# A change to a kernel

A Trainium2 kernel in raw Bass. Each change is traced through the code before it is run; then its result is given, and at the end why.

## The inputs

From the reference program:

~~~python
kernel_name = 'mk_flamingo_gated_d4_seqx_r8_7a48c4'
~~~

The reference program's inputs, by name, type and shape:

~~~text
x: float32 [8, 128, 128]
ctx_1024: float32 [8, 77, 128]
mask_Bx1xS2_ik0: int32 [8, 1, 77]
mask_Bx1xSxS2_ik1: int32 [8, 1, 128, 77]
g_xattn: float32 [4]
g_ffn: float32 [4]
L0_xattn_Wu: float32 [128, 32]
L0_xattn_Wv: float32 [128, 32]
L0_ffn_gate_w: float32 [8, 128]
L0_ffn_wg: float32 [8, 128, 176]
L0_ffn_wu: float32 [8, 128, 176]
L0_ffn_wd: float32 [8, 176, 128]
L0_ffn_swg: float32 [128, 352]
L0_ffn_swu: float32 [128, 352]
L0_ffn_swd: float32 [352, 128]
L1_xattn_Wq: float32 [128, 128]
L1_xattn_bq: float32 [128]
L1_ffn_ln_g: float32 [128]
L1_ffn_ln_b: float32 [128]
L1_ffn_router_w: float32 [128, 8]
L1_ffn_up_W: float32 [8, 128, 512]
L1_ffn_up_b: float32 [8, 512]
L1_ffn_down_W: float32 [8, 512, 128]
L1_ffn_down_b: float32 [8, 128]
L1_ffn_spec0_W: float32 [2, 512, 512]
L1_ffn_spec0_b: float32 [2, 512]
L1_ffn_ln0_g: float32 [2, 512]
L1_ffn_ln0_b: float32 [2, 512]
L1_ffn_spec1a_W: float32 [2, 512, 256]
L1_ffn_spec1a_b: float32 [2, 256]
L1_ffn_spec1b_W: float32 [2, 256, 512]
L1_ffn_spec1b_b: float32 [2, 512]
L1_ffn_ln1_g: float32 [2, 512]
L1_ffn_ln1_b: float32 [2, 512]
L1_ffn_spec2_W: float32 [2, 512, 512]
L1_ffn_spec2_b: float32 [2, 512]
L2_xattn_W: float32 [128, 256]
L2_xattn_b: float32 [128]
L2_ffn_w_gate: float32 [352, 128]
L2_ffn_w_up: float32 [352, 128]
L2_ffn_w_down: float32 [128, 352]
L3_xattn_Wq: float32 [8, 8]
L3_xattn_Wk: float32 [8, 8]
L3_xattn_Wv: float32 [8, 8]
L3_xattn_Wo: float32 [128, 128]
L3_xattn_bo: float32 [128]
L3_ffn_router_w: float32 [128, 8]
L3_ffn_router_b: float32 [8]
L3_ffn_w1: float32 [8, 128, 512]
L3_ffn_b1: float32 [8, 512]
L3_ffn_w2: float32 [8, 512, 128]
L3_ffn_b2: float32 [8, 128]
~~~

## The kernel

This version passes the check below. Parts that the changes do not touch are left out, as marked.

~~~python
import numpy as np
import concourse.bass as bass
from concourse import mybir
from contextlib import ExitStack
B, S, D = 8, 128, 128
T = B * S
KC = 77
NH, DK = 16, 8
R0 = 32
E = 8
HALF = 512
TH = HALF // S
I0 = 176
F1, F2 = 512, 256
F3 = 512
I2 = 352
QB = 16
EPS = 1e-5
MASKED = -1.0e30
# ... lines 20 to 22 left out
RING = (0, 1, 2, 3, 6, 7)
# ... lines 24 to 32 left out
    at = dict(raw=0)
    def area(unit, kind, base, cols, rows=128):
        raw = at["raw"] if at["raw"] + cols <= RAWCOLS else 0
        at["raw"] = raw + cols
        areas.append(dict(unit=unit, kind=kind, base=base, cols=cols, rows=rows, raw=raw, n=len(areas)))
# ... lines 38 to 57 left out
        unit = {0: 0, 1: E0P, 3: E0P + E}[layer] + e
        return dict(kind=kind, layer=layer, e=e, h=h, i=i, unit=unit, **more)
    def strips(unit, kinds=None):
# ... lines 61 to 71 left out
    before = {0: strips(0) + strips(1), 1: strips(E0P), 3: strips(E0P + E) + strips(E0P + E + 1)}
# ... lines 73 to 81 left out
        first = [piece("wgt", layer, e, k, 0) for k in range(2)] if e == 0 and h == 0 else []
# ... lines 83 to 138 left out
    for layer in (0, 1, 3):
# ... lines 140 to 179 left out
def program(nc, a, out):
    fp32, fp32r = mybir.dt.float32, mybir.dt.float32r
    bf16, i32, u32 = mybir.dt.bfloat16, mybir.dt.int32, mybir.dt.uint32
    ALU, ACT, AX = mybir.AluOpType, mybir.ActivationFunctionType, mybir.AxisListType
    BEFORE, ORDER, READERS, SLOT_FREE, AREAS = plan()
    NRING = len(RING)
# ... lines 186 to 189 left out
        u, kind = r["unit"], r["kind"]
# ... lines 191 to 198 left out
        layer, e = (1, u - E0P) if u < E0P + E else (3, u - E0P - E)
# ... lines 200 to 218 left out
    with ctx:
        def sb(name, shape, dt=fp32):
            return ctx.enter_context(nc.sbuf_tensor(name, shape, dt))
        def sem(name):
            return ctx.enter_context(nc.semaphore(name))
        X = sb("X", [128, B, D])
        XN = sb("XN", [128, B, D])
        XT = sb("XT", [128, T])
        XTh = sb("XTh", [128, T], fp32r)
# ... lines 228 to 230 left out
        CT = sb("CT", [128, B * KC])
        V1 = sb("V1", [KC, B, NH * (DK + 1)])
        RAW = sb("RAW", [128, RAWCOLS])
# ... lines 234 to 243 left out
        G = sb("G", [128, 4, HALF])
        turned_at = nc.sbuf_base
        SN = sb("SN", [128, 2, 4 * HALF])
        XM = nc.alloc_sbuf_tensor_at("XM", [128, B, D], fp32, offset=turned_at)
# ... lines 248 to 253 left out
        ATT = over("ATT", 0, [128, 8 * HALF])
        ATT3 = over("ATT3", 1, [128, 8 * HALF])
        ATT2 = over("ATT2", 2, [128, 8 * HALF])
        QT = ATT[:, 0:T]
# ... lines 258 to 260 left out
        ON = ATT2[:, 2048:3072]
        TMP = ATT3[:, 0:D]
# ... lines 263 to 266 left out
        CSB = ATT2[:, 0:T]
        QA = ATT[:, 0:T]
        QC = ATT[:, 1024:2048]
# ... lines 270 to 276 stand in the diff
        ones = sb("ones", [1, 128])
# ... lines 278 to 284 left out
        GW0 = sb("GW0", [128, E])
        WQ1 = sb("WQ1", [128, D])
        BQ1 = sb("BQ1", [128, 1])
# ... lines 288 to 293 left out
        ROW = over("ROW", 3, [33, 4 * F1])
        ROWr = sb("ROWr", [33, 4 * F1], fp32r)
        DB1 = sb("DB1", [128, E])
        W2A = sb("W2A", [128, 2 * D])
        B2A = sb("B2A", [1, D])
        W2R = sb("W2R", [128, 3, 3, D])
        W2S = [sb("W2S0", [128, I2]), sb("W2S1", [128, I2])]
        W2Q = over("W2Q", 3, [128, 2 * I2 + 3 * D])
# ... lines 302 to 309 left out
        MI = nc.alloc_sbuf_tensor_at("MI", [128, B * KC], i32, offset=hidden_at + hidden_bytes + 4 * 2752)
        MB1 = sb("MB1", [128, B * KC], bf16)
        MB3 = nc.alloc_sbuf_tensor_at("MB3", [128, B * KC], bf16, offset=ctx_at + 4 * 10 * B * E)
        ANY = sb("ANY", [128, B])
        CS = sb("CS", [128, B])
        ST = sb("ST", [128, B, 6])
        MV = sb("MV", [128, B, 2])
        VE = sb("VE", [128, B])
        RSTD = sb("RSTD", [128, B])
        MHALF = sb("MHALF", [128, B])
        MX = sb("MX", [128, NH])
        RC = sb("RC", [128, NH])
# ... lines 322 to 324 left out
        YW = nc.alloc_sbuf_tensor_at("YW", [128, T], fp32, offset=ctx_at)
        RM = sb("RM", [128, 4, B])
# ... lines 327 to 333 stand in the diff
        pool_const, pool_step = sem("pool_const"), sem("pool_step")
# ... lines 335 to 341 stand in the diff
        a0_pt, a0_ptc, a0_o = sem("a0_pt"), sem("a0_ptc"), sem("a0_o")
        q_full, q_ready = sem("q_full"), sem("q_ready")
        v1_ready, k3_full, k3_ready, v3_full, v3_ready = (sem("v1_ready"), sem("k3_full"), sem("k3_ready"),
# ... lines 345 to 348 left out
        ont_full, ont_ready, wo_full = sem("ont_full"), sem("ont_ready"), sem("wo_full")
        max_done = sem("max_done")
        csb_ready, a2_full = sem("csb_ready"), sem("a2_full")
# ... lines 352 to 354 left out
        y0_full, y0_copied, y_turned = sem("y0_full"), sem("y0_copied"), sem("y_turned")
        y_added, x_done = sem("y_added"), sem("x_done")
        act_high = sem("act_high")
        ring_full, act_freed, dve_freed = sem("ring_full"), sem("act_freed"), sem("dve_freed")
        split_done, down_full, down_free = sem("split_done"), sem("down_full"), sem("down_free")
        tvar_ready, trstd_ready, norm_done = sem("tvar_ready"), sem("trstd_ready"), sem("norm_done")
        wq_ready, wq_full, wq_copied, xq_ready = sem("wq_ready"), sem("wq_full"), sem("wq_copied"), sem("xq_ready")
# ... lines 362 to 368 stand in the diff
        def unit_used(eng, unit):
            if unit < E0P:
                eng.wait_ge(y0_full, 2)
# ... lines 372 to 374 left out
        def reader(j):
            name, n = READERS[j]
            return {"act": act_freed, "dve": dve_freed, "split": split_done}[name], n
# ... lines 378 to 388 stand in the diff
            (LG1[:, 0:8], a["L1_ln0_g_cols"]), (LG1[:, 8:16], a["L1_ln1_g_cols"]),
            (LB1[:, 0:8], a["L1_ln0_b_cols"]), (LB1[:, 8:16], a["L1_ln1_b_cols"]),
            (DB1[:, :], a["L1_down_b_T"]), (B2A[:, :], a["L2_b_row"]),
            (WQK[:, :], a["L3_WqkvT_heads"]), (WO3[:, :], a["L3_Wo_T"]), (BO3[:, :], a["L3_bo_row"]),
# ... lines 393 to 401 stand in the diff
                k = min(128, I2 - 128 * c)
                LAYER2.append((W2R[0:k, m, c, :], a[name][128 * c:128 * c + k, :]))
        LAYER2.append((W2R[:, 2, :, :].rearrange("p c k -> p (c k)")[:, 0:I2], a["L2_ffn_w_down"]))
        SMALL_IN = 16 * len(SMALL)
        block = ctx.enter_context(nc.Block())
        @block.sync
        def _(sp):
# ... lines 409 to 412 left out
            for r in AREAS:
                if r["after_strip"]:
                    sp.wait_ge(lo_done, r["after_strip"])
                for c, n, src in area_loads(r):
                    dst = RAW[0:r["rows"], r["raw"] + c:r["raw"] + c + n]
# ... lines 418 to 426 stand in the diff
                                 a["mask_Bx1xSxS2_ik1"].rearrange("b o q k -> q (b o) k")).then_inc(mask3_in, 16)
            for h in range(2):
                sp.wait_ge(x_done, h + 1)
# ... lines 430 to 433 left out
        def _(pool):
            steps = [0]
            def step(ins):
                steps[0] += 1
                ins.then_inc(pool_step, 1)
                pool.wait_ge(pool_step, steps[0])
# ... lines 440 to 450 left out
            g.memset(MHALF[:, :], -0.5).then_inc(pool_const, 1)
            for e in range(E):
                last = g.memset(REV[:, :, e:e + 1], float(E - e))
# ... lines 454 to 461 stand in the diff
                hi, lo = weights(r, s["c0"], s["c1"])
                g.tensor_tensor(lo, RAW[0:r["rows"], r["raw"] + s["c0"]:r["raw"] + s["c1"]], hi.bitcast(fp32),
                                ALU.subtract).then_inc(lo_done, 1)
            def mixture(layer):
                for s in ORDER[layer]:
                    if s["kind"] == "split":
                        low_part(s)
                    elif s["kind"] in ("spec0", "spec1b"):
                        i = TH * s["h"] + s["i"]
                        pool.wait_ge(tvar_ready, s["norm"])
                        g.tensor_tensor(RSTD[:, i:i + 1], VE[:, i:i + 1], MHALF[:, 0:1], ALU.pow).then_inc(trstd_ready, 1)
                    elif s["kind"] == "down" and s["i"] == 3 and s["e"] > 0:
                        d = s["down"]
                        pool.wait_ge(down_free, d)
                        y = XT[:, s["h"] * HALF:(s["h"] + 1) * HALF]
                        if s["add"] > 1:
                            pool.wait_ge(y_added, s["add"] - 1)
                        g.tensor_tensor(y, y, YW[:, (d % 2) * HALF:(d % 2 + 1) * HALF], ALU.add).then_inc(y_added, 1)
            def prepare(layer):
                for s in BEFORE[layer]:
                    low_part(s)
# ... lines 483 to 493 left out
            step(g.memset(PICK[:, :], 0.0))
            for k in range(3):
# ... lines 496 to 501 stand in the diff
                          CTX[:, :, :].rearrange("k b (h d) -> k b h d", h=NH)).then_inc(v1_ready, 1)
# ... lines 503 to 518 left out
            mixture(3)
# ... lines 520 to 540 stand in the diff
                    if kind in ("split", "quantise", "down", "down0", "spec0", "spec1b"):
# ... lines 542 to 589 left out
            def attention(first, scale):
                g0 = first * NG
                for i in range(B * NG + EVAC_LAG):
# ... lines 593 to 597 left out
                    if i < B * NG:
                        act.wait_ge(sub_done, g + 1)
# ... lines 600 to 606 stand in the diff
                copy(CT[:, i * 4 * KC:(i + 1) * 4 * KC], PS[4 + i][:, 0:4 * KC]).then_inc(ct_ready, 1)
            turned(0)
# ... lines 609 to 625 left out
            mixture(0, 0)
            for i in range(2):
# ... lines 628 to 669 stand in the diff
                copy(ONT[:, i * HALF:(i + 1) * HALF], PS[i][:, :]).then_inc(ont_ready, 1)
            turned(7, split=True)
            mixture(2, 3)
        @block.vector
        def _(dve):
            v = nc.vector
            steps = [0]
            def step(ins):
                steps[0] += 1
                ins.then_inc(dve_step, 1)
            def settle():
                dve.wait_ge(dve_step, steps[0])
            def now(ins):
                step(ins)
# ... lines 684 to 704 stand in the diff
                r = s["area"]
                if s["strip"] == r["first"]:
# ... lines 707 to 711 left out
            def prepare(layer):
                for s in BEFORE[layer]:
                    high_part(s)
# ... lines 715 to 764 left out
            def mixture(n, layer):
# ... lines 766 to 794 left out
                for s in ORDER[layer]:
# ... lines 796 to 832 left out
                    elif kind in ("spec0", "spec1b"):
                        tile_stats(s)
                        late = [s]
                        if i == TH - 1:
                            for m in ready:
                                tile_scale(m)
                            ready, late = [s], []
                    elif kind == "down" and i == 3:
                        owed.append(s)
                    for m in ready:
# ... lines 843 to 856 stand in the diff
                    return PS[g % 3][:, 0:GH * KC].rearrange("p (h k) -> p h k", h=GH)
# ... lines 858 to 888 left out
                for i in range(B * NG + WEIGH_LAG):
# ... lines 890 to 895 left out
                    if g0 <= g < g0 + B * NG and g % NG == NG - 1:
                        evacuate(g)
# ... lines 898 to 905 stand in the diff
                per = lambda i: QS[p, i, 0:nb].rearrange("p (b o) -> p b o", o=1).to_broadcast([parts, nb, QB])
# ... lines 907 to 941 stand in the diff
            dve.wait_ge(tg_ready, 1)
            now(v.tensor_scalar(ANY[:, :], ANY[:, :], tg(1), None, ALU.mult))
# ... lines 944 to 954 stand in the diff
                v.tensor_tensor(SUB[:, i * 4 * KC:(i + 1) * 4 * KC].rearrange("p (b k) -> p b k", b=4),
                                PS[4 + i][:, 0:4 * KC].rearrange("p (b k) -> p b k", b=4),
                                MX[:, 4 * i:4 * i + 4].rearrange("p (b o) -> p b o", o=1).to_broadcast([128, 4, KC]),
                                ALU.subtract).then_inc(a0_sub, 1)
            dve.wait_ge(a0_exp, 2)
# ... lines 960 to 1033 stand in the diff
            def mm(o, l, r, start=True, stop=True):
                return t_.matmul(o, l, r, start=start, stop=stop)
# ... lines 1036 to 1039 left out
            def turn(k, src, ready):
                for h in range(2):
                    for t in range(TH):
                        i = TH * h + t
                        ready(i)
                        last = t_.transpose(PS[6 + h][:, t * S:(t + 1) * S], src(i), ident[:, :])
                    last.then_inc(xnt_full, 1)
            def normed(n, buf):
                return lambda i: buf[:, i, :], lambda i: pe.wait_ge(xn_ready, n * B + i + 1)
            def logits(n, w, k):
                for t in range(B):
                    if t % TH == 0:
                        pe.wait_ge(xt_ready, 2 * k + t // TH + 1)
                    last = mm(PS[4][:, t * E:(t + 1) * E], XT[:, t * S:(t + 1) * S], w)
                last.then_inc(logit_full, 1)
            def ring(j):
                if j >= NRING:
                    pe.wait_ge(*reader(j - NRING))
                return PS[RING[j % NRING]]
            def mixture(n, layer, first_xtl):
                for s in ORDER[layer]:
                    kind = s["kind"]
                    if kind in ("split", "quantise", "route"):
                        continue
# ... lines 1064 to 1067 left out
                    def use(kind):
                        r = area_of(u, kind)
                        if i == 0:
                            pe.wait_ge(lo_done, r["ready"])
# ... lines 1072 to 1078 stand in the diff
                            mm3(ring(j + m)[:, 0:2 * I0], xt, w, True, True).then_inc(ring_full, 1)
# ... lines 1080 to 1089 left out
                    elif kind == "down0":
# ... lines 1091 to 1096 left out
                        first, last = e == 0 and i == 0, e == E0P - 1 and i == 2
                        ins = mm3(PS[4 + h][:, :], w, cols(HID[s["buf"]], i * HALF, HALF, rows), first, last)
                        if last:
# ... lines 1100 to 1106 stand in the diff
                        r = use("inner")
                        o = ring(j)
                        for f in range(4):
                            if i == 0:
                                pe.wait_ge(split_done, hidden_ready(u, h, ("up",), f))
                            at = f * width + i * 128
# ... lines 1113 to 1214 left out
            pe.wait_ge(in_ctx, 16)
            for b in range(B):
                last = t_.transpose(PS[4 + b // 4][:, (b % 4) * KC:(b % 4 + 1) * KC], CTX[:, b, :], ident[0:KC, 0:KC])
# ... lines 1218 to 1224 stand in the diff
            for i in range(2):
# ... lines 1226 to 1244 left out
            mixture(0, 0, 0)
# ... lines 1246 to 1251 stand in the diff
            pe.wait_ge(v1_ready, 1)
            pe.wait_ge(q_ready, 2)
# ... lines 1254 to 1256 left out
            mixture(1, 1, 2)
# ... lines 1258 to 1313 stand in the diff
            for b in range(B):
# ... lines 1315 to 1320 stand in the diff
                mm(PS[i][:, :], BD3[:, 0, :], XT[:, i * HALF:(i + 1) * HALF]).then_inc(q_full, 1)
            pe.wait_ge(v3_ready, 2)
# ... lines 1323 to 1343 left out
GH = 4
NG = NH // GH
# ... lines 1346 to 1386 left out
~~~

## The check

Each version is built for the chip and then run in the instruction-level simulator with its race detector on. The run must end, and the outputs must be finite and agree with the reference within bounds. A version can fail by a data race, a semaphore race, a deadlock, NaN or inf, wrong values, a read of memory that it has not written, or a refusal by the build. The simulator fills memory that was never written with NaN and refuses most reads of bytes that still belong to an earlier tile. The race detector takes semaphore waits and drains, with what follows from them, as order. Queue order serves between TensorE's matmuls and transposes, except in the row-tile case below; on another engine it does not order a compute instruction's write after an earlier compute instruction's read, whatever the distance. It also counts as data races, when nothing orders them, two engines on one PSUM bank and 32-partition quadrant, reads included; two matmuls from different row tiles of one tiling mode into one bank and quadrant; and two Pool instructions in which different Q7 cores both read or both write the same 16 partitions, the cores being counted from each operand's start partition. A wait on an engine's compute instruction covers its earlier compute instructions. Most reads of SBUF or PSUM bytes last written under another tensor's name are refused, padding included.

## Change 1, to the kernel above

~~~diff
--- before.py
+++ after.py
@@ -270,7 +270,7 @@
         QD = ATT[:, 2048:3072]
         XQ = ATT2[:, 0:T]
         HG = ATT2[:, 1024:1024 + 2 * I2]
-        HQ = ATT2[:, 2048:2048 + 2 * I2]
+        HQ = ATT[:, 3072:3072 + 2 * I2]
         HQT = ATT3[:, 0:2 * 3 * S]
         ident = sb("ident", [128, 128])
         identb = sb("identb", [128, 128], bf16)
@@ -327,7 +327,8 @@
         WG = sb("WG", [128, B * E])
         QS = sb("QS", [128, 2, 64])
         PS = [ctx.enter_context(nc.psum_tensor(f"PS{i}", [128, HALF], fp32)) for i in range(8)]
-        in_x, in_ctx, in_small = sem("in_x"), sem("in_ctx"), sem("in_small")
+        in_x, in_ctx, in_first, in_small = sem("in_x"), sem("in_ctx"), sem("in_first"), sem("in_small")
+        in_rows = sem("in_rows")
         in_w2 = sem("in_w2")
         mask1_in, mask3_in = sem("mask1_in"), sem("mask3_in")
         loaded = [sem(f"loaded{r['n']}") for r in AREAS]
@@ -335,7 +336,8 @@
         dve_step, act_step = sem("dve_step"), sem("act_step")
         const_copied = sem("const_copied")
         var_ready, rstd_ready, xn_ready = sem("var_ready"), sem("rstd_ready"), sem("xn_ready")
-        xnt_full, xt_ready, xtl_ready = sem("xnt_full"), sem("xt_ready"), sem("xtl_ready")
+        xnt_full, xt_ready = sem("xnt_full"), sem("xt_ready")
+        xth_ready, xtl_ready = sem("xth_ready"), sem("xtl_ready")
         ctxt_full, ct_ready = sem("ctxt_full"), sem("ct_ready")
         tg_ready = sem("tg_ready")
         a0_up, a0_upc, a0_s, a0_sub, a0_exp = sem("a0_up"), sem("a0_upc"), sem("a0_s"), sem("a0_sub"), sem("a0_exp")
@@ -362,7 +364,7 @@
         f2_up, f2_silu, f2_q, f2_t, f2_tc, f2_down = (sem("f2_up"), sem("f2_silu"), sem("f2_q"), sem("f2_t"),
                                                       sem("f2_tc"), sem("f2_down"))
         f2_used = sem("f2_used")
-        row_ready = sem("row_ready")
+        row_ready, rowr_zero = sem("row_ready"), sem("rowr_zero")
         stored = sem("stored")
         def copied_out(g):
             return (pt_dve, g // NG + 1) if g % NG == NG - 1 else (pt_act, (NG - 1) * (g // NG) + g % NG + 1)
@@ -378,11 +380,14 @@
         def weights(r, c0, c1, rows=None):
             rows = r["rows"] if rows is None else rows
             return WH[0:rows, r["base"] + c0:r["base"] + c1], WL[0:rows, r["base"] + c0:r["base"] + c1]
-        SMALL = [
+        FIRST = [
             (Wu[:, :], a["L0_xattn_Wu"]), (Wv[:, :], a["L0_xattn_Wv"]),
             (GB[:, 0:4], a["g_xattn"].partition_broadcast(128)),
             (GB[:, 4:8], a["g_ffn"].partition_broadcast(128)),
-            (GW0[:, :], a["L0_gate_T"]), (WQ1[:, :], a["L1_Wq_T"]), (BQ1[:, :], a["L1_bq_col"]),
+            (GW0[:, :], a["L0_gate_T"]),
+        ]
+        SMALL = [
+            (WQ1[:, :], a["L1_Wq_T"]), (BQ1[:, :], a["L1_bq_col"]),
             (LNG[:, 0:1], a["L1_ln_g_col"]), (LNG[:, 1:2], a["L1_ln_b_col"]),
             (RW1[:, :], a["L1_ffn_router_w"]), (UB1[:, :], a["L1_up_b_cols"]),
             (SB1[:, 0:4], a["L1_spec1a_b_cols"]), (SB1[:, 4:12], a["L1_spec2_b_cols"]),
@@ -393,9 +398,10 @@
             (RW3[:, :], a["L3_ffn_router_w"]), (RB3[:, :], a["L3_ffn_router_b"].partition_broadcast(128)),
             (FB3[:, :], a["L3_b1_cols"]), (DB3[:, :], a["L3_b2_T"]),
         ]
+        ROWS = []
         for p in (0, 32):
-            SMALL.append((ROW[p:p + 1, 0:2 * F1], a["L1_spec0_b_row"]))
-            SMALL.append((ROW[p:p + 1, 2 * F1:4 * F1], a["L1_spec1b_b_row"]))
+            ROWS.append((ROW[p:p + 1, 0:2 * F1], a["L1_spec0_b_row"]))
+            ROWS.append((ROW[p:p + 1, 2 * F1:4 * F1], a["L1_spec1b_b_row"]))
         LAYER2 = [(W2A[:, :], a["L2_W_T"])]
         for m, name in enumerate(("L2_ffn_w_gate", "L2_ffn_w_up")):
             for c in range(3):
@@ -418,9 +424,15 @@
                     if len(src.shape) == 3:
                         dst = dst.rearrange("p (c n) -> p c n", c=src.shape[1])
                     sp.dma_start(dst, src).then_inc(loaded[r["n"]], 16)
+                if r["unit"] == 1 and r["kind"] == "down_rest":
+                    for dst, src in SMALL:
+                        sp.dma_start(dst, src).then_inc(in_small, 16)
                 if r["unit"] == E0P and r["kind"] == "up":
                     for dst, src in LAYER2:
                         sp.dma_start(dst, src).then_inc(in_w2, 16)
+                    sp.wait_ge(y0_full, 2)
+                    for dst, src in ROWS:
+                        sp.dma_start(dst, src).then_inc(in_rows, 16)
                 if r["unit"] == E0P + E + 1 and r["kind"] == "down":
                     sp.wait_ge(down_full, LAST1["down"])
                     sp.dma_start(MI[:, :].rearrange("q (b k) -> q b k", b=B),
@@ -454,8 +466,10 @@
             last.then_inc(pool_const, 1)
             pool.wait_ge(pool_const, 6)
             def rstd(n):
-                pool.wait_ge(var_ready, n + 1)
-                g.tensor_tensor(RSTD[:, :], VE[:, :], MHALF[:, :], ALU.pow).then_inc(rstd_ready, 1)
+                for h in range(2):
+                    c = slice(TH * h, TH * h + TH)
+                    pool.wait_ge(var_ready, 2 * n + h + 1)
+                    g.tensor_tensor(RSTD[:, c], VE[:, c], MHALF[:, c], ALU.pow).then_inc(rstd_ready, 1)
             def low_part(s):
                 r = s["area"]
                 pool.wait_ge(hi_done, s["strip"])
@@ -496,6 +510,7 @@
                 step(g.affine_select(out=PICK[:, :], in_=PICK[:, :], compare_op=ALU.not_equal, fill=1.0,
                                      base=-32 * k, pattern=[[-1, E]], channel_multiplier=1))
             prepare(0)
+            g.memset(ROWr[:, :].bitcast(fp32), 0.0).then_inc(rowr_zero, 1)
             pool.wait_ge(in_ctx, 16)
             step(g.memset(V1[:, :, :], 1.0))
             g.tensor_copy(V1[:, :, :].rearrange("k b (h d) -> k b h d", h=NH)[:, :, :, 0:DK],
@@ -520,21 +535,20 @@
         @block.scalar
         def _(act):
             s = nc.scalar
-            for dst, src in SMALL:
-                act.dma_start(dst, src).then_inc(in_small, 16)
+            for dst, src in FIRST:
+                act.dma_start(dst, src).then_inc(in_first, 16)
             def copy(o, i):
                 return s.activation(o, i, ACT.Copy)
             def turned(k, split=False, affine=False):
                 for h in range(2):
                     act.wait_ge(xnt_full, 2 * k + h + 1)
                     c = slice(h * HALF, (h + 1) * HALF)
-                    dsts = [XT[:, c]] + ([XTh[:, c]] if split else [])
-                    for d in dsts:
+                    for d, ready in ((XT[:, c], xt_ready), (XTh[:, c], xth_ready))[0:1 + split]:
                         if affine:
                             last = s.activation(d, PS[6 + h][:, :], ACT.Identity, scale=LNG[:, 0:1], bias=LNG[:, 1:2])
                         else:
                             last = copy(d, PS[6 + h][:, :])
-                    last.then_inc(xt_ready, 1)
+                        last.then_inc(ready, 1)
             def mixture(n, layer):
                 for s_ in ORDER[layer]:
                     kind = s_["kind"]
@@ -600,7 +614,7 @@
                         if i >= 3:
                             act.wait_ge(pt_full, g - 2)
                         s.activation(group(PB, g), group(SUB, g), ACT.Exp, scale=scale).then_inc(exp_done, 1)
-            act.wait_ge(in_small, SMALL_IN)
+            act.wait_ge(in_first, 16 * len(FIRST))
             s.activation(TG[:, :], GB[:, :], ACT.Tanh).then_inc(tg_ready, 1)
             for i in range(2):
                 act.wait_ge(ctxt_full, i + 1)
@@ -628,42 +642,44 @@
                 act.wait_ge(y0_full, i + 1)
                 copy(XT[:, i * HALF:(i + 1) * HALF], PS[4 + i][:, :]).then_inc(y0_copied, 1)
             turned(2)
+            act.wait_ge(in_small, SMALL_IN)
             for i in range(2):
                 act.wait_ge(q_full, i + 1)
                 s.activation(QT[:, i * HALF:(i + 1) * HALF], PS[i][:, :], ACT.Identity, bias=BQ1[:, 0:1]).then_inc(q_ready, 1)
             attention(0, float(DK) ** -0.5)
             turned(3, split=True, affine=True)
             mixture(1, 1)
-            turned(4)
-            act.wait_ge(wq_full, 1)
-            copy(W2Q[:, 0:I2], PS[0][:, 0:I2])
-            copy(W2Q[:, I2:2 * I2], PS[1][:, 0:I2])
-            for c in range(3):
-                k = min(128, I2 - 128 * c)
-                last = copy(W2Q[0:k, 2 * I2 + c * D:2 * I2 + (c + 1) * D], PS[2][0:k, c * D:(c + 1) * D])
-            last.then_inc(wq_copied, 1)
-            turned(5)
-            for t in range(B):
-                act.wait_ge(f2_up, t + 1)
-                if t >= 2:
-                    act.wait_ge(f2_q, t - 1)
-                s.activation(HG[:, (t % 2) * I2:(t % 2 + 1) * I2], PS[2 * (t % 2)][:, 0:I2], ACT.Silu).then_inc(f2_silu, 1)
-                act.wait_ge(f2_t, t + 1)
-                copy(HQT[:, 3 * S * (t % 2):3 * S * (t % 2) + 2 * S], PS[4 + t % 2][:, 0:2 * S])
-                copy(HQT[0:I2 - 256, 3 * S * (t % 2) + 2 * S:3 * S * (t % 2 + 1)],
-                     PS[4 + t % 2][0:I2 - 256, 2 * S:3 * S]).then_inc(f2_tc, 1)
-            turned(6)
             for i in range(2):
                 act.wait_ge(k3_full, i + 1)
                 copy(K3T[:, i * 4 * KC:(i + 1) * 4 * KC], PS[2 + i][:, 0:4 * KC]).then_inc(k3_ready, 1)
-            for i in range(2):
-                act.wait_ge(q_full, i + 3)
-                copy(QT[:, i * HALF:(i + 1) * HALF], PS[i][:, :]).then_inc(q_ready, 1)
             for i in range(2):
                 act.wait_ge(v3_full, i + 1)
                 last = copy(V1[:, 4 * i:4 * i + 4, :].rearrange("k b (h d) -> k (b h) d", h=NH)[:, :, 0:DK],
                             PS[4 + i][0:KC, :].rearrange("k (n d) -> k n d", d=DK))
                 last.then_inc(v3_ready, 1)
+            act.wait_ge(wq_full, 1)
+            copy(W2Q[:, 0:I2], PS[2][:, 0:I2])
+            copy(W2Q[:, I2:2 * I2], PS[3][:, 0:I2])
+            for c in range(3):
+                k = min(128, I2 - 128 * c)
+                last = copy(W2Q[0:k, 2 * I2 + c * D:2 * I2 + (c + 1) * D], PS[4][0:k, c * D:(c + 1) * D])
+            last.then_inc(wq_copied, 1)
+            turned(4)
+            turned(5)
+            for p in range(B // 2):
+                for t in (2 * p, 2 * p + 1):
+                    m = t % 2
+                    act.wait_ge(f2_up, t + 1)
+                    s.activation(HG[:, m * I2:(m + 1) * I2], PS[2 * m][:, 0:I2], ACT.Silu).then_inc(f2_silu, 1)
+                for t in (2 * p, 2 * p + 1):
+                    m = 3 * S * (t % 2)
+                    act.wait_ge(f2_t, t + 1)
+                    copy(HQT[:, m:m + 2 * S], PS[4 + t % 2][:, 0:2 * S])
+                    copy(HQT[0:I2 - 256, m + 2 * S:m + 3 * S], PS[4 + t % 2][0:I2 - 256, 2 * S:3 * S]).then_inc(f2_tc, 1)
+            turned(6)
+            for i in range(2):
+                act.wait_ge(q_full, i + 3)
+                copy(QT[:, i * HALF:(i + 1) * HALF], PS[i][:, :]).then_inc(q_ready, 1)
             attention(B, float(D) ** -0.5)
             for i in range(2):
                 act.wait_ge(ont_full, i + 1)
@@ -684,21 +700,31 @@
                 settle()
             def tg(i):
                 return TG[:, i:i + 1]
-            def norm(n, src, dst):
-                for t in range(B):
+            def stats(n, h, src):
+                tiles = range(TH * h, TH * h + TH)
+                for t in tiles:
                     step(v.bn_stats(ST[:, t, :], src[:, t, :]))
                 settle()
-                for t in range(B):
+                for t in tiles:
                     step(v.bn_aggr(MV[:, t, :], ST[:, t, :]))
                 settle()
-                v.tensor_scalar(VE[:, :], MV[:, :, 1], EPS, None, ALU.add).then_inc(var_ready, 1)
-                dve.wait_ge(rstd_ready, n + 1)
-                for t in range(B):
+                c = slice(TH * h, TH * h + TH)
+                v.tensor_scalar(VE[:, c], MV[:, c, 1], EPS, None, ALU.add).then_inc(var_ready, 1)
+            def scaled(n, h, src, dst):
+                dve.wait_ge(rstd_ready, 2 * n + h + 1)
+                for t in range(TH * h, TH * h + TH):
                     v.tensor_scalar(dst[:, t, :], src[:, t, :], MV[:, t, 0:1], RSTD[:, t:t + 1],
                                     ALU.subtract, ALU.mult).then_inc(xn_ready, 1)
-            def low_of_xt(k, n):
+            def norm(n, src, dst, arrive=None):
                 for h in range(2):
-                    dve.wait_ge(xt_ready, 2 * k + h + 1)
+                    if arrive:
+                        arrive(h)
+                    stats(n, h, src)
+                for h in range(2):
+                    scaled(n, h, src, dst)
+            def low_of_xt(n):
+                for h in range(2):
+                    dve.wait_ge(xth_ready, 2 * n + h + 1)
                     c = slice(h * HALF, (h + 1) * HALF)
                     v.tensor_tensor(XTl[:, c], XT[:, c], XTh[:, c].bitcast(fp32), ALU.subtract).then_inc(xtl_ready, 1)
             def high_part(s):
@@ -843,14 +869,18 @@
                         tile_scale(m)
                 for s in owed:
                     weigh(s)
-            def summed(n, last=False):
-                for h in range(2):
+            def stream(h):
+                return X[:, TH * h:TH * h + TH, :].rearrange("p b d -> p (b d)")
+            def summed(n):
+                def arrive(h):
                     dve.wait_ge(y_turned, 2 * n + h + 1)
-                    xh = X[:, TH * h:TH * h + TH, :].rearrange("p b d -> p (b d)")
-                    v.tensor_tensor(xh, PS[6 + h][:, :], xh, ALU.add).then_inc(x_done if last else dve_step, 1)
-                    if not last:
-                        steps[0] += 1
-                settle()
+                    now(v.tensor_tensor(stream(h), PS[6 + h][:, :], stream(h), ALU.add))
+                return arrive
+            def gated(full, bank, gain):
+                def arrive(h):
+                    dve.wait_ge(full, h + 1)
+                    now(v.scalar_tensor_tensor(stream(h), PS[bank + h][:, :], gain, stream(h), ALU.mult, ALU.add))
+                return arrive
             def attention(first, layer):
                 g0 = first * NG
                 def bank(g):
@@ -898,8 +928,13 @@
                     g = g0 + i - WEIGH_LAG + 1
                     if g >= g0 and g % NG == NG - 1:
                         weighted(g // NG)
+                        if layer == 1 and g // NG - first == TH - 1:
+                            settle()
+                            stats(3, 0, X)
+                        if layer == 1 and g // NG == first:
+                            bias_rows()
                 settle()
-            def quantise(src, dst, n, parts=128, scratch=None):
+            def quantise(src, n, parts=128, scratch=None):
                 nb = n // QB
                 p = slice(0, parts)
                 blk = lambda x: x.rearrange("p (b k) -> p b k", k=QB)
@@ -907,35 +942,36 @@
                 now(v.tensor_reduce(QS[p, 0, 0:nb], blk(src), AX.X, ALU.max, apply_absolute_value=True))
                 now(v.tensor_scalar(QS[p, 0, 0:nb], QS[p, 0, 0:nb], 1.0 / 6.0, 1e-12, ALU.mult, ALU.max))
                 now(v.reciprocal(QS[p, 1, 0:nb], QS[p, 0, 0:nb]))
-                now(v.tensor_scalar(QS[p, 1, 0:nb], QS[p, 1, 0:nb], 1.0 - 2.0 ** -23, None, ALU.mult))
                 m, q = (x[p, 0:n] for x in (scratch or (QA, QC)))
-                now(v.tensor_tensor(blk(m), blk(src), per(1), ALU.mult))
-                now(v.tensor_scalar(m.bitcast(u32), m.bitcast(u32), 0x7FFFFFFF, None, ALU.bitwise_and))
-                now(v.tensor_scalar(q, m, 1.0, None, ALU.max))
-                now(v.tensor_scalar(q.bitcast(u32), q.bitcast(u32), 0x7F800000, None, ALU.bitwise_and))
-                now(v.scalar_tensor_tensor(m, q, 1.5 * 2.0 ** 22, m, ALU.mult, ALU.add))
-                now(v.scalar_tensor_tensor(q, q, -1.5 * 2.0 ** 22, m, ALU.mult, ALU.add))
-                now(v.tensor_tensor(blk(q), blk(q), per(0), ALU.mult))
-                return v.scalar_tensor_tensor(dst.bitcast(u32), src.bitcast(u32), 0x80000000, q.bitcast(u32),
-                                              ALU.bitwise_and, ALU.bitwise_or)
+                now(v.scalar_tensor_tensor(blk(m), blk(src), 1.0 - 2.0 ** -23, per(1), ALU.mult, ALU.mult))
+                now(v.tensor_scalar(q.bitcast(u32), m.bitcast(u32), 0x7F800000, None, ALU.bitwise_and))
+                now(v.tensor_scalar(q, q, 1.5 * 2.0 ** 22, 1.5 * 2.0 ** 22, ALU.mult, ALU.max))
+                now(v.tensor_tensor(m, m, q, ALU.add))
+                now(v.tensor_tensor(m, m, q, ALU.subtract))
+            def scaled_back(dst, n, parts=128, scratch=None):
+                nb = n // QB
+                p = slice(0, parts)
+                blk = lambda x: x.rearrange("p (b k) -> p b k", k=QB)
+                m = (scratch or (QA, QC))[0][p, 0:n]
+                scale = QS[p, 0, 0:nb].rearrange("p (b o) -> p b o", o=1).to_broadcast([parts, nb, QB])
+                return v.tensor_tensor(blk(dst), blk(m), scale, ALU.mult)
             def quantise_weights(i):
                 if i == 0:
                     dve.wait_ge(in_w2, 16 * len(LAYER2))
                 if i < 6:
                     k = min(128, I2 - 128 * (i % 3))
                     w = W2R[0:k, i // 3, i % 3, :]
-                    now(quantise(w, w, D, k, W2S))
+                    quantise(w, D, k, W2S)
+                    now(scaled_back(w, D, k, W2S))
                 else:
                     w = W2R[:, 2, :, :].rearrange("p c k -> p (c k)")[:, 0:I2]
-                    quantise(w, w, I2, 128, W2S).then_inc(wq_ready, 1)
+                    quantise(w, I2, 128, W2S)
+                    scaled_back(w, I2, 128, W2S).then_inc(wq_ready, 1)
                     dve.wait_ge(wq_ready, 1)
             dve.wait_ge(in_x, 16)
-            for t in range(B):
-                step(v.bn_stats(ST[:, t, :], X[:, t, :]))
+            norm(0, X, XN)
             dve.wait_ge(pool_const, 6)
             v.tensor_copy(identb[:, :], ident[:, :]).then_inc(const_copied, 1)
-            settle()
-            norm(0, X, XN)
             dve.wait_ge(mask1_in, 16)
             now(v.tensor_scalar(SUB[:, 0:B * KC], MI[:, :], 0.0, None, ALU.not_equal))
             now(v.tensor_reduce(ANY[:, :], SUB[:, 0:B * KC].rearrange("p (b k) -> p b k", b=B), AX.X, ALU.max))
@@ -944,11 +980,12 @@
             v.tensor_scalar(MB1[:, :], MI[:, :], 0.0, MASKED, ALU.is_equal, ALU.mult).then_inc(const_copied, 1)
             dve.wait_ge(const_copied, 2)
             prepare(0)
-            dve.wait_ge(in_small, SMALL_IN)
-            now(v.memset(ROWr[:, :].bitcast(fp32), 0.0))
-            now(v.tensor_copy(ROWr[0:1, :], ROW[0:1, :]))
-            now(v.tensor_copy(ROWr[32:33, :], ROW[32:33, :]))
-            v.tensor_tensor(ROWr[32:33, :], ROW[32:33, :], ROWr[32:33, :].bitcast(fp32), ALU.subtract).then_inc(row_ready, 1)
+            def bias_rows():
+                dve.wait_ge(in_rows, 16 * len(ROWS))
+                dve.wait_ge(rowr_zero, 1)
+                now(v.tensor_copy(ROWr[0:1, :], ROW[0:1, :]))
+                now(v.tensor_copy(ROWr[32:33, :], ROW[32:33, :]))
+                v.tensor_tensor(ROWr[32:33, :], ROW[32:33, :], ROWr[32:33, :].bitcast(fp32), ALU.subtract).then_inc(row_ready, 1)
             for i in range(2):
                 dve.wait_ge(a0_s, i + 1)
                 now(v.tensor_reduce(MX[:, 4 * i:4 * i + 4], PS[4 + i][:, 0:4 * KC].rearrange("p (b k) -> p b k", b=4), AX.X, ALU.max))
@@ -960,74 +997,80 @@
             now(v.tensor_reduce(RC[:, 0:B], PB[:, 0:B * KC].rearrange("p (b k) -> p b k", b=B), AX.X, ALU.add))
             now(v.reciprocal(RC[:, 8:8 + B], RC[:, 0:B]))
             now(v.tensor_scalar(RC[:, 0:B], RC[:, 8:8 + B], tg(0), None, ALU.mult))
-            for i in range(2):
-                dve.wait_ge(a0_o, i + 1)
+            def weighted_values(h):
+                dve.wait_ge(a0_o, h + 1)
                 for t in range(TH):
-                    b = TH * i + t
-                    step(v.scalar_tensor_tensor(X[:, b, :], PS[i][:, t * D:(t + 1) * D], RC[:, b:b + 1], X[:, b, :],
+                    b = TH * h + t
+                    step(v.scalar_tensor_tensor(X[:, b, :], PS[h][:, t * D:(t + 1) * D], RC[:, b:b + 1], X[:, b, :],
                                                 ALU.mult, ALU.add))
-            settle()
-            norm(1, X, XN)
-            low_of_xt(1, 0)
+                settle()
+            norm(1, X, XN, weighted_values)
+            low_of_xt(0)
             mixture(0, 0)
-            summed(0)
-            norm(2, X, XN)
+            norm(2, X, XN, summed(0))
             prepare(1)
             attention(0, 1)
-            norm(3, X, XN)
-            dve.wait_ge(xn_ready, 4 * B)
-            norm(4, XN, XM)
+            stats(3, 1, X)
+            for h in range(2):
+                scaled(3, h, X, XN)
+                dve.wait_ge(xn_ready, 3 * B + TH * (h + 1))
+                stats(4, h, XN)
+            for h in range(2):
+                scaled(4, h, XN, XM)
             now(v.scalar_tensor_tensor(X[:, :, :].rearrange("p b d -> p (b d)"), XN[:, :, :].rearrange("p b d -> p (b d)"),
                                        tg(5), X[:, :, :].rearrange("p b d -> p (b d)"), ALU.mult, ALU.add))
-            low_of_xt(3, 1)
+            low_of_xt(1)
             mixture(1, 1)
-            summed(1)
-            norm(5, X, XN)
-            prepare(3)
-            now(v.tensor_reduce(CS[:, :], CT[:, :].rearrange("p (b k) -> p b k", b=B), AX.X, ALU.add))
-            v.tensor_scalar(CSB.rearrange("p (b s) -> p b s", b=B),
-                            CS[:, :].rearrange("p (b o) -> p b o", o=1).to_broadcast([128, B, S]), 1.0 / KC, None,
-                            ALU.mult).then_inc(csb_ready, 1)
-            for h in range(2):
-                dve.wait_ge(a2_full, h + 1)
-                xh = X[:, TH * h:TH * h + TH, :].rearrange("p b d -> p (b d)")
-                now(v.scalar_tensor_tensor(xh, PS[4 + h][:, :], tg(2), xh, ALU.mult, ALU.add))
-            norm(6, X, XN)
-            dve.wait_ge(xn_ready, 7 * B)
-            quantise(XN[:, :, :].rearrange("p b d -> p (b d)"), XQ, T).then_inc(xq_ready, 1)
-            dve.wait_ge(xq_ready, 1)
-            for t in range(B):
-                dve.wait_ge(f2_silu, t + 1)
-                hg = HG[:, (t % 2) * I2:(t % 2 + 1) * I2]
-                v.tensor_tensor(QD[:, 0:I2], hg, PS[2 * (t % 2) + 1][:, 0:I2], ALU.mult).then_inc(f2_used, 1)
-                dve.wait_ge(f2_used, t + 1)
-                if t >= 2:
-                    dve.wait_ge(f2_t, t - 1)
-                quantise(QD[:, 0:I2], HQ[:, (t % 2) * I2:(t % 2 + 1) * I2], I2).then_inc(f2_q, 1)
-                dve.wait_ge(f2_q, t + 1)
-                if t >= 1:
-                    dve.wait_ge(f2_down, t)
-                    now(v.scalar_tensor_tensor(X[:, t - 1, :], PS[6 + (t - 1) % 2][:, 0:D], tg(6), X[:, t - 1, :],
-                                               ALU.mult, ALU.add))
-            dve.wait_ge(f2_down, B)
-            now(v.scalar_tensor_tensor(X[:, B - 1, :], PS[6 + (B - 1) % 2][:, 0:D], tg(6), X[:, B - 1, :], ALU.mult, ALU.add))
-            dve.wait_ge(mask3_in, 16)
-            now(v.tensor_scalar(MB3[:, :], MI[:, :], 0.0, MASKED, ALU.is_equal, ALU.mult))
             for m in range(3):
                 last = v.tensor_tensor(BD3[:, m, :].rearrange("p (h e) -> p h e", h=NH),
                                        WQK[:, m * DK:(m + 1) * DK].rearrange("p (o e) -> p o e", o=1).to_broadcast([128, NH, DK]),
                                        HM[:, :].rearrange("p (h o) -> p h o", o=1).to_broadcast([128, NH, DK]), ALU.mult)
             last.then_inc(bd3_ready, 1)
-            norm(7, X, XN)
+            now(v.tensor_reduce(CS[:, :], CT[:, :].rearrange("p (b k) -> p b k", b=B), AX.X, ALU.add))
+            v.tensor_scalar(CSB.rearrange("p (b s) -> p b s", b=B),
+                            CS[:, :].rearrange("p (b o) -> p b o", o=1).to_broadcast([128, B, S]), 1.0 / KC, None,
+                            ALU.mult).then_inc(csb_ready, 1)
+            norm(5, X, XN, summed(1))
+            prepare(3)
+            dve.wait_ge(mask3_in, 16)
+            now(v.tensor_scalar(MB3[:, :], MI[:, :], 0.0, MASKED, ALU.is_equal, ALU.mult))
+            norm(6, X, XN, gated(a2_full, 0, tg(2)))
+            for h in range(2):
+                dve.wait_ge(xn_ready, 6 * B + TH * (h + 1))
+                quantise(XN[:, TH * h:TH * h + TH, :].rearrange("p b d -> p (b d)"), HALF)
+                scaled_back(XQ[:, h * HALF:(h + 1) * HALF], HALF).then_inc(xq_ready, 1)
+                dve.wait_ge(xq_ready, h + 1)
+            def down_added(p):
+                dve.wait_ge(f2_down, 2 * p + 2)
+                for t in (2 * p, 2 * p + 1):
+                    step(v.scalar_tensor_tensor(X[:, t, :], PS[6 + t % 2][:, 0:D], tg(6), X[:, t, :], ALU.mult, ALU.add))
+                settle()
+            for p in range(B // 2):
+                for t in (2 * p, 2 * p + 1):
+                    dve.wait_ge(f2_silu, t + 1)
+                    m = t % 2
+                    v.tensor_tensor(QD[:, m * I2:(m + 1) * I2], HG[:, m * I2:(m + 1) * I2], PS[2 * m + 1][:, 0:I2],
+                                    ALU.mult).then_inc(f2_used, 1)
+                dve.wait_ge(f2_used, 2 * p + 2)
+                quantise(QD[:, 0:2 * I2], 2 * I2)
+                if p >= 1:
+                    down_added(p - 1)
+                    dve.wait_ge(f2_t, 2 * p)
+                if p == B // 4 + 1:
+                    stats(7, 0, X)
+                scaled_back(HQ, 2 * I2).then_inc(f2_q, 1)
+                dve.wait_ge(f2_q, p + 1)
+            down_added(B // 2 - 1)
+            stats(7, 1, X)
+            for h in range(2):
+                scaled(7, h, X, XN)
             attention(B, 3)
+            norm(8, X, XN, gated(wo_full, 2, tg(3)))
+            low_of_xt(2)
+            mixture(2, 3)
             for h in range(2):
-                dve.wait_ge(wo_full, h + 1)
-                xh = X[:, TH * h:TH * h + TH, :].rearrange("p b d -> p (b d)")
-                now(v.scalar_tensor_tensor(xh, PS[2 + h][:, :], tg(3), xh, ALU.mult, ALU.add))
-            norm(8, X, XN)
-            low_of_xt(7, 2)
-            mixture(2, 3)
-            summed(2, last=True)
+                dve.wait_ge(y_turned, 4 + h + 1)
+                v.tensor_tensor(stream(h), PS[6 + h][:, :], stream(h), ALU.add).then_inc(x_done, 1)
         @block.tensor
         def _(pe):
             t_ = nc.tensor
@@ -1072,7 +1115,7 @@
                         return r
                     if kind == "gate_up":
                         if i == 0:
-                            pe.wait_ge(xtl_ready, first_xtl + 2)
+                            pe.wait_ge(xtl_ready, first_xtl + h + 1)
                         xt = cols(x, i * S, S)
                         for m, name in enumerate(("gate", "up")):
                             w = weights(use(name), 0, 2 * I0)
@@ -1100,7 +1143,7 @@
                             ins.then_inc(y0_full, 1)
                     elif kind == "up":
                         w = weights(use("up"), i * 128, (i + 1) * 128)
-                        pe.wait_ge(xtl_ready, first_xtl + 2)
+                        pe.wait_ge(xtl_ready, first_xtl + h + 1)
                         mm3(ring(j)[:, :], w, x, True, True).then_inc(ring_full, 1)
                     elif kind in ("spec1a", "spec2"):
                         width = F2 if kind == "spec1a" else F1
@@ -1218,7 +1261,7 @@
                 if b % 4 == 3:
                     last.then_inc(ctxt_full, 1)
             turn(0, *normed(0, XN))
-            pe.wait_ge(in_small, SMALL_IN)
+            pe.wait_ge(in_first, 16 * len(FIRST))
             for i in range(2):
                 pe.wait_ge(xt_ready, i + 1)
                 mm(PS[i][0:R0, :], Wu[:, :], XT[:, i * HALF:(i + 1) * HALF]).then_inc(a0_up, 1)
@@ -1246,6 +1289,7 @@
             pe.wait_ge(split_done, LAST0["hid"])
             turn_back(0)
             turn(2, *normed(2, XN))
+            pe.wait_ge(in_small, SMALL_IN)
             for i in range(2):
                 pe.wait_ge(xt_ready, 4 + i + 1)
                 mm(PS[i][:, :], WQ1[:, :], XT[:, i * HALF:(i + 1) * HALF]).then_inc(q_full, 1)
@@ -1258,56 +1302,6 @@
             pe.wait_ge(y_added, LAST1["add"])
             pe.wait_ge(act_freed, LAST1["act"])
             turn_back(1)
-            turn(4, *normed(5, XN))
-            pe.wait_ge(csb_ready, 1)
-            pe.wait_ge(in_w2, 16 * len(LAYER2))
-            for t in range(B):
-                if t % TH == 0:
-                    pe.wait_ge(xt_ready, 8 + t // TH + 1)
-                o = PS[4 + t // TH][:, (t % TH) * D:(t % TH + 1) * D]
-                mm(o, XT[:, t * S:(t + 1) * S], W2A[:, 0:D], True, False)
-                mm(o, CSB[:, t * S:(t + 1) * S], W2A[:, D:2 * D], False, False)
-                last = mm(o, ones[:, :], B2A[:, :], False, True)
-                if t % TH == TH - 1:
-                    last.then_inc(a2_full, 1)
-            pe.wait_ge(wq_ready, 1)
-            for m in range(2):
-                for c in range(3):
-                    k = min(128, I2 - 128 * c)
-                    t_.transpose(PS[m][:, c * 128:c * 128 + k], W2R[0:k, m, c, :], ident[0:k, 0:k])
-            wd = W2R[:, 2, :, :].rearrange("p c k -> p (c k)")
-            for c in range(3):
-                k = min(128, I2 - 128 * c)
-                last = t_.transpose(PS[2][0:k, c * D:(c + 1) * D], wd[:, c * 128:c * 128 + k], ident[:, :])
-            last.then_inc(wq_full, 1)
-            turn(5, lambda i: XQ[:, i * D:(i + 1) * D], lambda i: pe.wait_ge(xq_ready, 1))
-            pe.wait_ge(wq_copied, 1)
-            def down2(t):
-                pe.wait_ge(f2_tc, t + 1)
-                for c in range(3):
-                    k = min(128, I2 - 128 * c)
-                    at = 3 * S * (t % 2) + c * S
-                    last = mm(PS[6 + t % 2][:, 0:D], HQT[0:k, at:at + S], W2Q[0:k, 2 * I2 + c * D:2 * I2 + (c + 1) * D], c == 0, c == 2)
-                last.then_inc(f2_down, 1)
-            def up2(t):
-                if t % TH == 0:
-                    pe.wait_ge(xt_ready, 10 + t // TH + 1)
-                if t >= 2:
-                    pe.wait_ge(f2_used, t - 1)
-                mm(PS[2 * (t % 2)][:, 0:I2], XT[:, t * S:(t + 1) * S], W2Q[:, 0:I2])
-                mm(PS[2 * (t % 2) + 1][:, 0:I2], XT[:, t * S:(t + 1) * S], W2Q[:, I2:2 * I2]).then_inc(f2_up, 1)
-            up2(0)
-            pe.wait_ge(xt_ready, 12)
-            for t in range(B):
-                if t + 1 < B:
-                    up2(t + 1)
-                pe.wait_ge(f2_q, t + 1)
-                for c in range(3):
-                    k = min(128, I2 - 128 * c)
-                    last = t_.transpose(PS[4 + t % 2][0:k, c * S:(c + 1) * S],
-                                        HQ[:, (t % 2) * I2 + c * 128:(t % 2) * I2 + c * 128 + k], ident[:, :])
-                last.then_inc(f2_t, 1)
-                down2(t)
             pe.wait_ge(bd3_ready, 1)
             for i in range(2):
                 mm(PS[2 + i][:, 0:4 * KC], BD3[:, 1, :], CT[:, i * 4 * KC:(i + 1) * 4 * KC]).then_inc(k3_full, 1)
@@ -1315,6 +1309,60 @@
                 last = mm(PS[4 + b // 4][0:KC, (b % 4) * D:(b % 4 + 1) * D], CT[:, b * KC:(b + 1) * KC], BD3[:, 2, :])
                 if b % 4 == 3:
                     last.then_inc(v3_full, 1)
+            pe.wait_ge(csb_ready, 1)
+            pe.wait_ge(in_w2, 16 * len(LAYER2))
+            out2 = lambda t: PS[t // TH][:, (t % TH) * D:(t % TH + 1) * D]
+            for t in range(B):
+                mm(out2(t), CSB[:, t * S:(t + 1) * S], W2A[:, D:2 * D], True, False)
+                mm(out2(t), ones[:, :], B2A[:, :], False, False)
+            pe.wait_ge(wq_ready, 1)
+            pe.wait_ge(k3_ready, 2)
+            pe.wait_ge(v3_ready, 2)
+            for m in range(2):
+                for c in range(3):
+                    k = min(128, I2 - 128 * c)
+                    t_.transpose(PS[2 + m][:, c * 128:c * 128 + k], W2R[0:k, m, c, :], ident[0:k, 0:k])
+            wd = W2R[:, 2, :, :].rearrange("p c k -> p (c k)")
+            for c in range(3):
+                k = min(128, I2 - 128 * c)
+                last = t_.transpose(PS[4][0:k, c * D:(c + 1) * D], wd[:, c * 128:c * 128 + k], ident[:, :])
+            last.then_inc(wq_full, 1)
+            turn(4, *normed(5, XN))
+            for t in range(B):
+                if t % TH == 0:
+                    pe.wait_ge(xt_ready, 8 + t // TH + 1)
+                last = mm(out2(t), XT[:, t * S:(t + 1) * S], W2A[:, 0:D], False, True)
+                if t % TH == TH - 1:
+                    last.then_inc(a2_full, 1)
+            turn(5, lambda i: XQ[:, i * D:(i + 1) * D], lambda i: pe.wait_ge(xq_ready, i // TH + 1))
+            pe.wait_ge(wq_copied, 1)
+            def up2(p):
+                if p % 2 == 0:
+                    pe.wait_ge(xt_ready, 10 + p // 2 + 1)
+                for t in (2 * p, 2 * p + 1):
+                    m = 2 * (t % 2)
+                    if p >= 1:
+                        pe.wait_ge(f2_used, t - 1)
+                    mm(PS[m][:, 0:I2], XT[:, t * S:(t + 1) * S], W2Q[:, 0:I2])
+                    mm(PS[m + 1][:, 0:I2], XT[:, t * S:(t + 1) * S], W2Q[:, I2:2 * I2]).then_inc(f2_up, 1)
+            up2(0)
+            for p in range(B // 2):
+                if p + 1 < B // 2:
+                    up2(p + 1)
+                pe.wait_ge(f2_q, p + 1)
+                for t in (2 * p, 2 * p + 1):
+                    for c in range(3):
+                        k = min(128, I2 - 128 * c)
+                        last = t_.transpose(PS[4 + t % 2][0:k, c * S:(c + 1) * S],
+                                            HQ[:, (t % 2) * I2 + c * 128:(t % 2) * I2 + c * 128 + k], ident[:, :])
+                    last.then_inc(f2_t, 1)
+                for t in (2 * p, 2 * p + 1):
+                    pe.wait_ge(f2_tc, t + 1)
+                    for c in range(3):
+                        k = min(128, I2 - 128 * c)
+                        at = 3 * S * (t % 2) + c * S
+                        last = mm(PS[6 + t % 2][:, 0:D], HQT[0:k, at:at + S], W2Q[0:k, 2 * I2 + c * D:2 * I2 + (c + 1) * D], c == 0, c == 2)
+                    last.then_inc(f2_down, 1)
             turn(6, *normed(7, XN))
             for i in range(2):
                 pe.wait_ge(xt_ready, 12 + i + 1)
~~~

### Trace

1. The diff, in its order.
 - `HQ` moves from `ATT2` to `ATT[:, 3072:3776]`.
 - New semaphores: `in_first`, `in_rows`, `xth_ready`, `rowr_zero`.
 - `SMALL` is cut into `FIRST` (ACT queue), `SMALL` (SP queue) and `ROWS` (SP queue, after `y0_full`).
 - Pool: `rstd` runs by halves of `VE`/`RSTD`, and the `ROWr` memset moves to Pool.
 - ACT: `turned` increments per destination. K3/V3 copies come before layer 2, `W2Q` copies read banks 2, 3, 4, and the layer-2 FFN runs in pairs of tiles.
 - DVE: `stats`/`scaled`/`norm` by halves, `gated`, a shorter `quantise` plus `scaled_back`, `bias_rows` inside attention, BD3/CSB/MB3 earlier.
 - PE: per-half `xtl_ready` waits. K3/V3 come first, the layer-2 projection is opened early in banks 0 and 1 and finished after `turn(4)`, and the FFN runs in pairs.

2. Loads. Does each reader still wait? `TG` and the first matmuls wait `in_first` at 16*5. ACT and PE wait `in_small` before `BQ1`/`WQ1`. DVE lost its own wait, but its later reads follow attention results that follow ACT's wait. `ROWS` waits `y0_full` 2, when PE has finished its layer-0 reads of the hidden buffers. `bias_rows` waits `in_rows` at 64 and `rowr_zero`. Whether an area `(1, "down_rest")` exists, and that layer-0 areas precede unit `E0P`, stands in left-out lines.

3. Norm by halves. For n = 3: `stats(3,0)` gives `var_ready` 7 and `stats(3,1)` 8; `scaled(3,0)` waits `rstd_ready` 7. `stats(4,0)` then overwrites `MV` and `VE` columns 0:4. Are the reads by `scaled(3,0)` ordered before that? `dve.wait_ge(xn_ready, 3 * B + TH * (h + 1))` is 28 and covers them. Pool's read of `VE` is covered by `rstd_ready` 7. `stats(7,0)` runs at p = 3, after `down_added(1)` finished tiles 2 and 3. Closed.

4. `xth_ready`. Splits occur at k = 1, 3, 7, giving counts 1 to 6. `low_of_xt(n)` waits 2n+h+1 and reads `XT` copied just before `XTh` on ACT. PE waits `first_xtl + h + 1` for the half it reads. Closed.

5. K3/V3 and the weight transposes. K3 fills banks 2 and 3, V3 banks 4 and 5, after `bd3_ready`, which DVE posts after `mixture(1,1)`; PE also waited `act_freed`. The transposes into banks 2, 3, 4 wait `k3_ready` 2 and `v3_ready` 2. ACT's `W2Q` copies wait `wq_full`; the first FFN writes wait `wq_copied`. Each V3 matmul is a whole group by itself, so shared banks do no harm there. Closed.

6. Layer-2 projection, banks 0 and 1. The first loop, for every t:
 `mm(out2(t), CSB[...], W2A[:, D:2 * D], True, False)`
 `mm(out2(t), ones[:, :], B2A[:, :], False, False)`
 with `out2 = lambda t: PS[t // TH][:, (t % TH) * D:(t % TH + 1) * D]`, so tiles 0 to 3 share bank 0, at columns 0, 128, 256, 384. The finishing matmul, `last = mm(out2(t), XT[...], W2A[:, 0:D], False, True)`, comes only after `turn(4)`. Do four groups opened in one bank survive each other's start? The Trainium skill's PSUM page says a starting matmul clears the written bits of the whole 2 KiB bank over the quadrants it writes, data kept, and that a later non-starting matmul overwrites where the bit is clear.

7. By hand, bank 0, all 128 partitions.
 - t = 0: start clears the bank, writes 0:128, sets those bits; the ones matmul adds the bias.
 - t = 1: start clears the whole bank, the bits of 0:128 included; only 128:256 are set.
 - t = 2: clears again; only 256:384 are set.
 - t = 3: clears again; only 384:512 are set at the end.
 - Finishing, t = 0: bits of 0:128 are clear, so XT·W2A overwrites CSB·W2A + B2A. The same holds for t = 1 and 2. For t = 3 the bits are set and it adds.
 Bank 1 repeats this for t = 4 to 7: only t = 7 is right.

8. Does anything between set the bits again? The matmuls and transposes between go to banks 2, 3, 4 and, in `turn(4)`, 6 and 7. None writes bank 0 or 1. The removed code finished all three matmuls of tile t before starting tile t+1, so a later start cleared nothing still needed. Tiles 0, 1, 2, 4, 5, 6 therefore lose the context mean and bias terms.

9. Does the loss reach the output? `gated(a2_full, 0, tg(2))` adds tanh(gate) times banks 0 and 1 into `X`, which feeds norms 7 and 8, the final sum and the store. `XN` of norm 6, and so the quantised FFN, is changed as well. All values stay finite. A gate of zero would hide it, and the inputs' values are not printed.

10. FFN pairs. `HQ` ends at column 3776 of 4096, clear of `QA`, `QC`, `QD`. p = 0: `up2(0)`, `up2(1)` with `f2_used` 1 and 2, then `f2_q` 1, four tiles' banks 0 to 3 protected since DVE's `f2_used` follows `f2_silu`. Bank 7 was read by ACT's `turned(5)`; the down matmul waits `f2_tc`, a later ACT instruction. p = 3: `f2_t` 6 guards `HQ`, `f2_down` 6 guards `down_added(2)`. No cycle: `up2(p+1)` needs DVE's product for pair p, and `up2(2)` also `xt_ready` 12, which ACT posts in `turned(5)`.

11. `quantise`. The addend is 1.5·2^22 times the power of two of |m|, at least 1.5·2^22. Adding and subtracting rounds m to half its binade for either sign. The scratch is settled by `now` at each line. `XQ` over `CSB` is written after `a2_full`, so after PE's reads. Closed.

12. The order on semaphores holds wherever lines are printed; the left-out Pool order and area kinds are the remaining unknowns. The certain fault is step 7: interleaved accumulation groups in banks 0 and 1, met on every schedule and raising no error. The forecast is wrong values in six of eight tiles' layer-2 projection.

Verdict before the run: it gives wrong values (chance of passing: 4 in 100).

### Result

The version failed with a data race.

~~~text
PsumBankConflict: PSUM bank conflict (core 0): PE WRITE(PS7) and the earlier Activation READ(PS7) both use PSUM bank 7, partitions 0-31, and nothing orders them: the earlier instruction is Activation instruction #22 and engine PE is only synchronized with Activation instructions through #21.
Prior Instruction I-665 : ACT Activation out=[dt.float32r@XTh_set+512:[[1024, 128], [1, 512]]] in=[dt.float32@PS7_set:[[512, 128], [1, 512]], 0, 1, 0] func=ActivationFunctionType.Copy  update:S[xth_ready]++1
Current Instruction I-4624 :  PE Matmult out=[dt.float32@PS7_set:[[512, 128], [1, 352]]] in=[dt.float32r@WH_set+352:[[6144, 128], [1, 352]], dt.float32r@XTh_set+256:[[1024, 128], [1, 128]]] start_tensor_calc=True stop_tensor_calc=False tile_size=(128, 128) tile_position=(0, 0) 
  F
~~~

## Trying a fix

PE's write to bank 7 is not ordered after ACT instruction #22, the `XTh_set+512` copy that `turned(1, split=True)` makes of half 1. `RING` puts bank 7 at its sixth place. The write's stationary operand is `XTh_set+256`, tile 2 of half 0, and the write has 352 columns, so it is a `gate_up` matmul: three tiles of two matmuls reach place 5. The old wait for `first_xtl + 2` covered both halves' copies; the new `first_xtl + h + 1` covers only half 0's when h is 0. The `up` wait has the same slip. PE must wait for `xth_ready` at `first_xtl + 2` before any ring write; placed in `mixture`, this serves all three calls and leaves `xtl_ready` by halves. Steps 6 and 7 found a separate fault: later tiles' starts clear banks 0 and 1. Only the first tile in each bank may start.

~~~diff
--- before.py
+++ after.py
@@ -1101,4 +1101,5 @@
                 return PS[RING[j % NRING]]
             def mixture(n, layer, first_xtl):
+                pe.wait_ge(xth_ready, first_xtl + 2)
                 for s in ORDER[layer]:
                     kind = s["kind"]
@@ -1314,5 +1315,5 @@
             out2 = lambda t: PS[t // TH][:, (t % TH) * D:(t % TH + 1) * D]
             for t in range(B):
-                mm(out2(t), CSB[:, t * S:(t + 1) * S], W2A[:, D:2 * D], True, False)
+                mm(out2(t), CSB[:, t * S:(t + 1) * S], W2A[:, D:2 * D], t % TH == 0, False)
                 mm(out2(t), ones[:, :], B2A[:, :], False, False)
             pe.wait_ge(wq_ready, 1)
~~~

ACT posts `xth_ready` 2, 4 and 6 after its half-1 copies, and PE issues each turn before its mixture, so the wait closes the bank 7 race without a cycle; the last call's `first_xtl` is likely 4. In banks 0 and 1 one start clears the bits, later tiles overwrite clear columns, and the finishing matmuls add. The main risk is another race in the moved overlays and loads, whose left-out lines the first stop hid. Chance of passing: 72 in 100.

The patched version stopped with an error in the simulator.

~~~text
RuntimeError: I-7423: start=False matmul into PS0 outside an open accumulation group in that PSUM bank (none started, already stopped, or the data belongs to another group): missing start=True?
~~~

### A second try, on top of the first

The bank 7 race no longer shows; what fell short is the other half of the first patch. The message refuses I-7423, a matmul with start False into `PS0`, as outside an open group in that bank, and does not say which tile it is. The patched code ran four tiles' sums in the bank on tile 0's one start. Either opening tile 1 had no start of its own, or tile 0's finishing matmul, whose last argument is True, closed the group before tile 1's finishing matmul came. A start for every tile would bring back step 7's clearing. So a bank can carry one early sum: tiles 0 and 4 may open before `turn(4)`, and the other six must start, add and stop together, after the previous tile's stop. This keeps the early opening wherever a bank allows it.

~~~diff
--- before.py
+++ after.py
@@ -1314,7 +1314,9 @@
             pe.wait_ge(in_w2, 16 * len(LAYER2))
             out2 = lambda t: PS[t // TH][:, (t % TH) * D:(t % TH + 1) * D]
-            for t in range(B):
-                mm(out2(t), CSB[:, t * S:(t + 1) * S], W2A[:, D:2 * D], t % TH == 0, False)
+            def open2(t):
+                mm(out2(t), CSB[:, t * S:(t + 1) * S], W2A[:, D:2 * D], True, False)
                 mm(out2(t), ones[:, :], B2A[:, :], False, False)
+            for t in (0, TH):
+                open2(t)
             pe.wait_ge(wq_ready, 1)
             pe.wait_ge(k3_ready, 2)
@@ -1333,4 +1335,6 @@
                 if t % TH == 0:
                     pe.wait_ge(xt_ready, 8 + t // TH + 1)
+                if t % TH > 0:
+                    open2(t)
                 last = mm(out2(t), XT[:, t * S:(t + 1) * S], W2A[:, 0:D], False, True)
                 if t % TH == TH - 1:
~~~

Every tile now has one start and one stop, and in each bank a start follows the previous tile's stop, so the bits it clears belong to finished sums whose data stay. DVE reads a bank only after `a2_full`, posted on its fourth tile, and `CSB` is overwritten by `XQ` only after both counts. No wait is added, so no cycle. What remains is a later fault in layer 2's pairs or layer 3 that this stop hid. Chance of passing: 80 in 100.

The patched version passed the check.

The runs confirm that the race is gone and the final start and stop flags are accepted; the patched version was not run on a chip. It cures the faults with more order than needed: only bank 7 needs half 1's copy, and a wait before that bank's first job would spare the five ring jobs before it in the first mixture. "Only the first tile in each bank may start" holds only while another sum in the bank is unfinished: every tile now starts, each after the previous tile's stop. "A bank can carry one early sum" is not the chip's rule: one start and a stop on the fourth tile would, by the skill's rule, carry four. The simulator's message does not say which of the two causes it refused. Six early openings are given up.

## Why change 1 failed

The rule is in the message and in the Trainium skill's PSUM page: a PE write and an ACT read overlapping on one bank and quadrant raise `PSUM_COLLISION` and spoil data. Before the change, `low_of_xt` waited for an `xt_ready` posted after both copies of each half, so PE's wait for `first_xtl + 2` also ordered it after both bank reads. After the change, the wait for half 0 reaches only that half's `XTh` copy. A wait on `xt_ready` for half 1 reaches only the `XT` copy, the ACT instruction just before #22, and that is where the message has PE. So the split of the increment and the narrowed wait together left the `XTh` copy of half 1 uncovered. The kernel can therefore give wrong results on a chip; whether the two overlap there was not tried.

The second fault has its own rule, from the same page: a start clears the written bits of the whole bank over the quadrants it writes, so a sum left unfinished there is overwritten by its next matmul without start. For matmuls called as in this kernel, the simulator further refuses one without start outside an open group in the bank.

The trace in hindsight. Step 4 went wrong: "PE waits `first_xtl + h + 1` for the half it reads. Closed." It checked the `XT`, `XTh` and `XTl` operands and assumed that the same wait freed the banks that `turned` reads. Printed `RING`, `PS[6 + h]` in `turned` and the two separate increments showed otherwise. Step 12's statement that semaphore order holds wherever lines are printed falls with it.

Steps 6 to 9 stand by the skill's zero-region rule: four starts in one bank, finished later. The race came first, and no run had the original flags without it, so wrong values were never shown. Nor was it shown whether the simulator would have let the original flags run, so "raising no error" in step 12 is supported only for a chip. The first try's flags were refused for a different reason, a matmul outside an open group; the patched version gives each tile its own start and stop with no other tile's start in the same bank between them.

To carry over. When a ready signal is split or a wait is narrowed to one half, list everything the old wait implied, including the engine's reads of PSUM banks, and follow bank reuse by a ring through the first lap of jobs. When sums in one bank are opened early, check which start clears them and, for the simulator, which stop closes them; on a trn2 chip the stop has no effect.
